# A change to a kernel

A Trainium2 kernel in raw Bass. Each change is traced through the code before it is run; then its result is given, and at the end why.

## The inputs

From the reference program:

~~~python
kernel_name = 'mk_seq_postln_d2_jaxref_r8_0f54eb'
~~~

The reference program's inputs, by name, type and shape:

~~~text
L0_attn_x: float32 [1, 2048, 128]
L0_attn_W_dkv: float32 [128, 32]
L0_attn_W_uk: float32 [32, 512]
L0_attn_W_uv: float32 [32, 512]
L0_attn_W_dq: float32 [128, 64]
L0_attn_W_uq: float32 [64, 512]
L0_attn_W_qr: float32 [64, 256]
L0_attn_W_kr: float32 [128, 32]
L0_attn_W_out: float32 [512, 128]
L0_attn_idx_wq: float32 [128, 256]
L0_attn_idx_wk: float32 [128, 64]
L0_attn_idx_w: float32 [4]
L0_attn_raw_delta: float32 [16]
L0_ffn_w_router: float32 [128, 32]
L0_ffn_w_gate: float32 [32, 128, 128]
L0_ffn_w_up: float32 [32, 128, 128]
L0_ffn_w_down: float32 [32, 128, 128]
L1_attn_gate_W: float32 [1152, 128]
L1_attn_value_W: float32 [128, 128]
L1_attn_gamma: float32 [128]
L1_attn_beta: float32 [128]
L1_ffn_Wg: float32 [8, 128]
L1_ffn_W1: float32 [8, 128, 88]
L1_ffn_W3: float32 [8, 128, 88]
L1_ffn_W2: float32 [8, 88, 128]
L1_ffn_Ws1: float32 [128, 176]
L1_ffn_Ws3: float32 [128, 176]
L1_ffn_Ws2: float32 [176, 128]
~~~

## The kernel

This version passes the check below. Parts that the changes do not touch are left out, as marked.

~~~python
from contextlib import ExitStack
import numpy as np
import concourse.bass as bass
from concourse import mybir
F32 = mybir.dt.float32
U32 = mybir.dt.uint32
ALU = mybir.AluOpType
ACT = mybir.ActivationFunctionType
P = 128
L = 2048
D = 128
NT = L // P
CKV, CQ = 32, 64
NH, DH, DR = 8, 64, 32
HALF = DR // 2
NIH = 4
KTS, LW = 96, 64
NSEL = KTS - LW
SCALE = (DH + DR) ** -0.5
ROPE_BASE = 10000.0
QB = 16
NB = P // QB
GPB = 4
NG = NB * GPB
WIN = QB + LW
NS = P + WIN
PAD = LW
BIG = 1.0e30
LOW = -3.0e38
E0, C0 = 32, 80
NSLOT = E0 * C0
EG = 4
NEG = E0 // EG
SHIFTS = (0, -32, -16, -4, -1, 1, 4, 16, 32)
NGATE = len(SHIFTS)
ROLL = 32
E1, H1 = 8, 88
NHC = E1 + 2
CH = 512
NCH = L // CH
TPC = CH // P
LN_EPS = 1e-5
SUM_EPS = 1e-20
def keys_of(t):
    return P if t == 0 else P * t + LW
def chunks_of(t):
    return -(-keys_of(t) // CH)
def chunk_base(t):
    return sum(chunks_of(u) for u in range(t))
C_ID = 0
C_MASK = C_ID + P
C_MASK0 = C_MASK + NS
C_IM = C_MASK0 + NS
C_IM0 = C_IM + P
C_TRI = C_IM0 + P
C_IOTA = C_TRI + P
C_RA = C_IOTA + E0
C_RB = C_RA + NSEL
C_RC = C_RB + NSEL
C_ONES = C_RC + NSEL
C_EPS = C_ONES + P
C_PI = C_EPS + 1
C_N = C_PI + 1
def shape_constants():
# ... lines 65 to 71 left out
    local = (w[None, :] >= ql[:, None] + 1) & (w[None, :] <= ql[:, None] + LW)
    first = np.broadcast_to(w[None, :] < LW, (P, WIN))
    for base, loc in ((C_MASK, local), (C_MASK0, first)):
        c[:, base:base + P] = np.where(sel, 0, BIG)
        c[:, base + P:base + NS] = np.where(loc, 0, BIG)
# ... lines 77 to 100 left out
    tab = tab.reshape(NT, P, 6, HALF).transpose(1, 2, 0, 3)
    return c, np.ascontiguousarray(tab.reshape(P, 6 * NT * HALF)).astype(np.float32)
def program(nc, dram, out):
    with ExitStack() as ctx:
        def sb(name, shape, dt=F32):
            return ctx.enter_context(nc.sbuf_tensor(name, shape, dt))
        def sem(name):
            return ctx.enter_context(nc.semaphore(name))
        key_rows = nc.dram_tensor("key_rows", (L, P), F32, kind="Internal").ap()
        val_rows_h = nc.dram_tensor("val_rows", (PAD + L, CKV), F32, kind="Internal")
        val_rows = val_rows_h.ap()
        xslots = nc.dram_tensor("xslots", (NSLOT, D), F32, kind="Internal").ap()
        yslots = nc.dram_tensor("yslots", (NSLOT, D), F32, kind="Internal").ap()
# ... lines 114 to 134 left out
        w_i = sb("w_i", [P, NIH])
        w_router = sb("w_router", [P, E0])
        kiT = sb("kiT", [P, L])
        qiT = sb("qiT", [P, 2, L])
        cq_region = sb("cq_region", [P, L])
        cqT = cq_region[0:CQ, :]
        klocT = sb("klocT", [P, PAD + L])
        kmu = sb("kmu", [P, NT, DR])
        G = sb("G", [P, 2, NG, P])
        grow = G[:, 1, 0:NT, :]
        lrow = G[:, 1, NT:2 * NT, :]
        idxf = sb("idxf", [P, NSEL], U32)
        idx = sb("idx", [P, 2, NG], U32)
        R = sb("R", [P, 2, NIH, CH])
        SC = sb("SC", [P, 2, L])
        top = sb("top", [P, 4, 8])
        QF = sb("QF", [P, NH, P])
        qe = sb("qe", [P, NH, 2, HALF])
        qmu = sb("qmu", [P, NH, 2, HALF])
        qt = sb("qt", [P, 4, NH * 2, HALF])
        Q = sb("Q", [P, 2, P, NH])
        KT = sb("KT", [P, 2, GPB, P])
        S = sb("S", [P, 2, NS])
        PR = sb("PR", [P, 3, 2 * P])
        PT = sb("PT", [P, 2, 2 * P])
        V = sb("V", [WIN, 2, NB, CKV])
        ot_region = sb("ot_region", [P, 2 * NB * QB * NH])
        OT = ot_region[0:CKV, :].rearrange("p (a b q h) -> p a b q h", a=2, b=NB, q=QB)
# ... lines 163 to 171 left out
        r8 = sb("r8", [P, 8])
        r8i = sb("r8i", [P, 8], U32)
        rex = sb("rex", [P, E0])
        rlog = sb("rlog", [P, E0])
# ... lines 176 to 179 left out
        gm = sb("gm", [P, NT])
        slot_in = sb("slot_in", [P, NT], U32)
        slot_out = sb("slot_out", [P, NT], U32)
        zrow = sb("zrow", [P, 5 * P])
        w_value = kiT[:, 0:D]
# ... lines 185 to 192 left out
        psK = ctx.enter_context(nc.psum_tensor("psK", [P, CH], F32))
        psX = ctx.enter_context(nc.psum_tensor("psX", [P, CH], F32))
        psS = ctx.enter_context(nc.psum_tensor("psS", [P, CH], F32))
        psP = ctx.enter_context(nc.psum_tensor("psP", [P, CH], F32))
        psO = ctx.enter_context(nc.psum_tensor("psO", [P, CH], F32))
        psI = [ctx.enter_context(nc.psum_tensor(f"psI{i}", [P, CH], F32)) for i in range(2)]
        psM = ctx.enter_context(nc.psum_tensor("psM", [P, CH], F32))
        PX = psX[:, 0:P]
        names = """ld_cst ld_x ld_w ld_raw ld_late zeroed z_ready zslots kv_mm
            w_mm w_cp kproj kproj_cp lat_row mu_row key_l mu lrot kr_out val_out lT lT_cp rope rope_a
            i_mm i_relu comb im topk idx_ready q_mm q_a q_e q_chain qf_a q_t q_cp
            k_t k_ev s_mm s_min p_exp p_t p_cp pv orec p_nrm o_cp v_ld
            y_mm y_add bn ln_a x1_n x1d x1_t x1_cp lg_mm lg_e rt_a rt cum_mm lg_cp rte plc slots_ready ld_l1""".split()
        s = {n: sem("s_" + n) for n in names}
        s_we = [sem(f"s_we{i}") for i in range(2)]
        s_sct = [sem(f"s_sct{i}") for i in range(4)]
        s_g = [[sem(f"s_g{i}_{b}") for b in range(NB)] for i in range(2)]
        CHUNKS = L // CH
        N0, N1 = -3 * NB, NT * NB + NB + NB
        def load_experts(sp, k):
            for i, w in enumerate(("w_gate", "w_up", "w_down")):
                sp.dma_start(w_ex[:, k % 2, i, :, :],
                             dram[w][EG * k:EG * (k + 1)].rearrange("e h f -> h e f")).then_inc(s_we[k % 2], 16)
        def scatter(pool, t):
            pool.wait_ge(s["slots_ready"], t + 1)
            pool.indirect_dma_start(
                xslots, bass.IndirectOffsetOnAxis(ap=slot_in[:, t:t + 1], axis=0), x1[:, t % 4, :], None,
                bounds_check=NSLOT - 1, oob_is_err=False).then_inc(s_sct[t % 4], 16)
        with nc.Block() as block:
            @block.sync
            def _(sp):
# ... lines 224 to 253 left out
                for t in range(NT):
                    if t >= 2:
                        sp.wait_ge(s["pv"], NB * (t - 1))
                    if t == 0:
                        for b in range(4):
                            sp.dma_start(V[:, 0, b, :], val_rows[PAD:PAD + WIN, :]).then_inc(s["v_ld"], 16)
                        src = bass.AP(val_rows_h, 4 * QB * CKV, [[CKV, WIN], [QB * CKV, NB - 4], [1, CKV]])
                        sp.dma_start(V[:, 0, 4:, :], src).then_inc(s["v_ld"], 16)
                    else:
                        src = bass.AP(val_rows_h, P * t * CKV, [[CKV, WIN], [QB * CKV, NB], [1, CKV]])
                        sp.wait_ge(s["v_ld"], 16 * (4 + t))
                        sp.dma_start(V[:, t % 2, :, :], src).then_inc(s["v_ld"], 16)
                sp.wait_ge(s["i_relu"], 4 * chunk_base(NT))
                sp.dma_start(w_value, dram["value_W"]).then_inc(s["ld_l1"], 16)
                sp.dma_start(w_gates, dram["gate_W"]).then_inc(s["ld_l1"], 16)
# ... lines 269 to 284 left out
            def _(pool):
# ... lines 286 to 290 left out
                pool.wait_ge(s["kr_out"], 16)
                for t in range(NT):
                    pool.wait_ge(s["idx_ready"], t + 1)
                    if t == 1:
                        pool.wait_ge(s["lT"], NT)
                        pool.wait_ge(s["val_out"], 32)
                    for g in range(NG):
                        b = g // GPB
                        if t >= 2 and g % GPB == 0:
                            pool.wait_ge(s["pv"], NB * (t - 2) + b + 1)
                        pool.indirect_dma_start(
                            G[:, t % 2, g, :], None, key_rows,
                            bass.IndirectOffsetOnAxis(ap=idx[:, t % 2, g:g + 1], axis=0),
                        ).then_inc(s_g[t % 2][b], 16)
                    if t == 4:
                        pool.wait_ge(s["zslots"], 64)
                    if t >= 4:
                        scatter(pool, t - 4)
                for t in range(NT - 4, NT):
                    scatter(pool, t)
                for i in range(4):
                    pool.wait_ge(s_sct[i], 16 * NT // 4)
            @block.tensor
            def _(pe):
                pe.wait_ge(s["ld_w"], 16 * 7)
# ... lines 316 to 337 left out
                for j in range(2):
# ... lines 339 to 342 left out
                    mm.then_inc(s["w_mm"], 1)
                def index_pair(t, u):
                    c, pair = u // 2, u % 2
                    w = min(CH, keys_of(t) - CH * c)
                    m = 2 * chunk_base(t) + u
                    if m == 0:
                        pe.wait_ge(s["kproj_cp"], 4 * CHUNKS)
                    else:
                        pe.wait_ge(s["i_relu"], 2 * m)
                    for i in range(2):
                        lhs = qiT[64 * i:64 * i + 64, pair, P * t:P * (t + 1)]
                        pe.matmul(psI[i][:, 0:w], lhs, kiT[64 * i:64 * i + 64, CH * c:CH * c + w],
                                  start=True, stop=True).then_inc(s["i_mm"], 1)
                def q_project(t):
                    if t == 0:
                        pe.wait_ge(s["w_cp"], 3)
                        pe.wait_ge(s["kproj_cp"], 4 * CHUNKS)
                        pe.wait_ge(s["lat_row"], 4)
                        pe.wait_ge(s["mu"], 4)
                    if t >= 1:
                        pe.wait_ge(s["q_cp"], 2 * t)
                    pe.matmul(psM[:, :], cqT[:, P * t:P * (t + 1)], w_q[:, :], start=True,
                              stop=True).then_inc(s["q_mm"], 1)
                def q_transpose(t, j):
                    if j == 0:
                        pe.wait_ge(s["q_chain"], 10 * (t + 1))
                        pe.wait_ge(s["qf_a"], 3 * (t + 1))
                    else:
                        pe.wait_ge(s["q_cp"], 2 * t + 1)
                    for h in range(4):
                        mm = pe.transpose(psM[:, P * h:P * (h + 1)], QF[:, 4 * j + h, :], ident)
                    mm.then_inc(s["q_t"], 1)
                def front(n):
                    t, b = divmod(n, NB)
                    pe.wait_ge(s_g[t % 2][b], 64 * (t // 2 + 1))
                    if n >= 1:
                        pe.wait_ge(s["k_ev"], n)
                    else:
                        pe.wait_ge(s["lT_cp"], NT // 4)
                    for j in range(GPB):
                        mm = pe.transpose(psK[:, P * j:P * (j + 1)], G[:, t % 2, GPB * b + j, :], ident)
                    mm.then_inc(s["k_t"], 1)
                def scores(n):
                    t, b = divmod(n, NB)
                    pe.wait_ge(s["k_ev"], n + 1)
                    pe.wait_ge(s["q_cp"], 2 * t + 2)
                    if n >= 1:
                        pe.wait_ge(s["s_min"], n)
                    qb = Q[:, t % 2, QB * b:QB * (b + 1), :].rearrange("p q h -> p (q h)")
                    for j in range(GPB):
                        pe.matmul(psS[32 * j:32 * j + 32, 0:P], qb[:, 32 * j:32 * j + 32], KT[:, n % 2, j, :],
                                  start=True, stop=True, skip_group_check=True)
                    w0 = PAD if t == 0 and b < 4 else P * t + QB * b
                    pe.matmul(psS[:, P:NS], qb, klocT[:, w0:w0 + WIN],
                              start=True, stop=True, skip_group_check=True).then_inc(s["s_mm"], 1)
                def p_transpose(n):
                    pe.wait_ge(s["p_nrm"], n + 1)
                    if n >= 1:
                        pe.wait_ge(s["p_cp"], n)
                    for i in range(2):
                        mm = pe.transpose(psP[:, P * i:P * (i + 1)], PR[:, n % 3, P * i:P * (i + 1)], ident)
                    mm.then_inc(s["p_t"], 1)
                def weighted(n):
                    t, b = divmod(n, NB)
                    pe.wait_ge(s["p_cp"], n + 1)
                    pe.wait_ge(s["v_ld"], 16 * (5 + t))
# ... lines 409 to 419 left out
                def out_project(t):
                    pe.wait_ge(s["o_cp"], NB * (t + 1))
                    if t >= 1:
                        pe.wait_ge(s["rte"], t)
                    for h in range(NH):
                        mm = pe.matmul(PX, OT[:, t % 2, :, :, h].rearrange("p b q -> p (b q)"), w_vo[:, h, :],
                                       start=(h == 0), stop=(h == NH - 1), skip_group_check=True)
                    mm.then_inc(s["y_mm"], 1)
                def x1_transpose(t):
                    pe.wait_ge(s["x1_n"], t + 1)
                    pe.transpose(PX, x1[:, t % 4, :], ident).then_inc(s["x1_t"], 1)
                def router(t):
                    pe.wait_ge(s["x1_cp"], t + 1)
                    pe.matmul(PX[:, 0:E0], x1T[:, :], w_router[:, :], start=True, stop=True,
                              skip_group_check=True).then_inc(s["lg_mm"], 1)
                def cumulate(t):
                    pe.wait_ge(s["rt"], 5 * t + 4)
                    pe.matmul(PX[:, E0:2 * E0], cst[:, C_TRI:C_TRI + P], onehot[:, :], start=True, stop=False,
                              skip_group_check=True)
                    pe.matmul(PX[:, E0:2 * E0], ones, ohsum[:, :], start=False, stop=True,
                              skip_group_check=True).then_inc(s["cum_mm"], 1)
                for n in range(N0, N1):
                    st, b = divmod(n, NB)
                    if 0 <= n - 5 < NT * NB:
                        p_transpose(n - 5)
                    if 0 <= n - 6 < NT * NB:
                        weighted(n - 6)
                    if 0 <= n < NT * NB:
                        front(n)
                    if 0 <= n - 2 < NT * NB:
                        scores(n - 2)
                    if 0 <= st + 3 < NT and b < 2 * chunks_of(st + 3):
                        index_pair(st + 3, b)
                    if n == N0 + 1:
                        for i in range(NT // 4):
                            if i == 0:
                                pe.wait_ge(s["lrot"], 2)
                                pe.wait_ge(s["lat_row"], 4)
                                pe.wait_ge(s["zeroed"], 4)
                            if i >= 2:
                                pe.wait_ge(s["lT_cp"], i - 1)
                            for j in range(4):
                                pe.transpose([psK, psO][i % 2][:, P * j:P * (j + 1)], lrow[:, 4 * i + j, :],
                                             ident).then_inc(s["lT"], 1)
                    if 0 <= st + 1 < NT:
                        if b == 0:
                            q_project(st + 1)
                        if b == 4:
                            q_transpose(st + 1, 0)
                        if b == 5:
                            q_transpose(st + 1, 1)
                    if 0 <= st - 1 < NT and b == 7:
                        out_project(st - 1)
                    if 0 <= st - 2 < NT:
                        if b == 2:
                            x1_transpose(st - 2)
                        if b == 3:
# ... lines 477 to 480 left out
            def _(act):
# ... lines 482 to 511 left out
                for j in range(2):
                    act.wait_ge(s["w_mm"], 2 + j)
                    act.activation(w_vo[:, 4 * j:4 * j + 4, :].rearrange("p h d -> p (h d)"), psP[0:CKV, :],
                                   ACT.Copy).then_inc(s["w_cp"], 1)
                def relu_pair(t, u):
                    c, pair = u // 2, u % 2
                    w = min(CH, keys_of(t) - CH * c)
                    m = 2 * chunk_base(t) + u
                    if m // 2 >= 2:
                        act.wait_ge(s["comb"], 4 * (m // 2 - 1))
                    for i in range(2):
                        act.wait_ge(s["i_mm"], 2 * m + i + 1)
                        act.activation(R[:, (m // 2) % 2, 2 * pair + i, 0:w], psI[i][:, 0:w],
                                       ACT.Relu).then_inc(s["i_relu"], 1)
                def q_softplus(t):
                    act.wait_ge(s["q_chain"], 10 * t + 1)
                    if t >= 1:
                        act.wait_ge(s["q_t"], 2 * t)
                    act.activation(QF[:, :, 3 * DR:], psM[:, 0:NH * CKV].rearrange("p (h d) -> p h d", h=NH),
                                   ACT.Copy, scale=-SCALE).then_inc(s["qf_a"], 1)
                    act.activation(qe[:, :, :, :], qe[:, :, :, :], ACT.Exp).then_inc(s["q_e"], 1)
                    act.wait_ge(s["q_e"], 2 * t + 1)
                    act.activation(qe[:, :, :, :], qe[:, :, :, :], ACT.Ln, bias=1.0).then_inc(s["q_e"], 1)
                def q_copies(t):
                    act.wait_ge(s["q_chain"], 10 * t + 6)
                    act.activation(QF[:, :, DR:DR + HALF], QF[:, :, HALF:DR], ACT.Copy).then_inc(s["qf_a"], 1)
                    act.activation(QF[:, :, DR + HALF:2 * DR], QF[:, :, 0:HALF], ACT.Copy,
                                   scale=-1.0).then_inc(s["qf_a"], 1)
                def q_evac(t, j):
                    act.wait_ge(s["q_t"], 2 * t + j + 1)
                    if t >= 2 and j == 0:
                        act.wait_ge(s["s_mm"], NB * (t - 1))
                    act.activation(Q[:, t % 2, :, 4 * j:4 * j + 4].rearrange("p q h -> p h q"),
                                   psM[:, :].rearrange("p (h q) -> p h q", h=4), ACT.Copy).then_inc(s["q_cp"], 1)
                def exps(n):
                    act.wait_ge(s["s_min"], n + 1)
                    if n == 0:
                        act.wait_ge(s["zeroed"], 4)
                    if n >= 3:
                        act.wait_ge(s["p_t"], n - 2)
                    act.activation(PR[:, n % 3, 0:NS], S[:, n % 2, :], ACT.Exp, bias=nmin[:, n % 2:n % 2 + 1],
                                   scale=-1.0, accum_out=psumr[:, n % 4:n % 4 + 1]).then_inc(s["p_exp"], 1)
                def p_copy(n):
                    act.wait_ge(s["p_t"], n + 1)
                    if n >= 2:
                        act.wait_ge(s["pv"], n - 1)
                    act.activation(PT[:, n % 2, :], psP[:, 0:2 * P], ACT.Copy).then_inc(s["p_cp"], 1)
                def o_copy(n):
                    t, b = divmod(n, NB)
                    act.wait_ge(s["pv"], n + 1)
                    if b == 0 and t >= 2:
                        act.wait_ge(s["y_mm"], t - 1)
                    q = 32 * (n % 2)
                    act.activation(OT[:, t % 2, b, :, :].rearrange("p q h -> p (q h)"), psO[q:q + CKV, 0:P],
                                   ACT.Copy).then_inc(s["o_cp"], 1)
                def norm_scale(t):
                    act.wait_ge(s["bn"], 2 * t + 2)
                    act.activation(lnv[:, 0, 0:1], mv[:, 0, 1:2], ACT.Ln,
                                   bias=cst[:, C_EPS:C_EPS + 1]).then_inc(s["ln_a"], 1)
                    act.wait_ge(s["ln_a"], 2 * t + 1)
                    act.activation(lnv[:, 1, 0:1], lnv[:, 0, 0:1], ACT.Exp, scale=-0.5).then_inc(s["ln_a"], 1)
                def x1_copy(t):
                    act.wait_ge(s["x1_n"], t + 1)
                    act.activation(xr[:, t, :], x1[:, t % 4, :], ACT.Copy, scale=2.0).then_inc(s["x1d"], 1)
                    act.wait_ge(s["x1_t"], t + 1)
                    act.activation(x1T[:, :], PX, ACT.Copy).then_inc(s["x1_cp"], 1)
                def gate_exp(t):
                    act.wait_ge(s["rt"], 5 * t + 1)
                    act.activation(rex[:, :], rlog[:, :], ACT.Exp, bias=rsm[:, 0:1],
                                   accum_out=rsm[:, 1:2]).then_inc(s["lg_e"], 1)
                for n in range(N0, N1):
                    st, b = divmod(n, NB)
                    if 0 <= n - 7 < NT * NB:
                        o_copy(n - 7)
                    if 0 <= n - 5 < NT * NB:
                        p_copy(n - 5)
                    ri, bi = divmod(n - 1, NB)
                    if 0 <= ri + 3 < NT and bi < 2 * chunks_of(ri + 3):
                        relu_pair(ri + 3, bi)
                    if 0 <= n - 3 < NT * NB:
                        exps(n - 3)
                    if n == N0 + 1:
                        for i in range(NT // 4):
                            act.wait_ge(s["lT"], 4 * i + 4)
                            act.activation(klocT[:, PAD + CH * i:PAD + CH * (i + 1)], [psK, psO][i % 2][:, :],
                                           ACT.Copy).then_inc(s["lT_cp"], 1)
                    if 0 <= st + 1 < NT:
                        if b == 1:
                            q_softplus(st + 1)
                        if b == 3:
                            q_copies(st + 1)
                        if b == 5:
                            q_evac(st + 1, 0)
                        if b == 6:
# ... lines 606 to 614 left out
            def _(dve):
                rope = [0]
                def link(ins):
                    rope[0] += 1
                    ins.then_inc(s["rope"], 1)
                    dve.wait_ge(s["rope"], rope[0])
# ... lines 621 to 646 left out
                for h in range(2):
                    dve.wait_ge(s["kv_mm"], h + 1)
                    kr = [psS, psM][h][:, :].rearrange("p (t d) -> p t d", d=64)[:, :, 0:DR]
                    dve.tensor_scalar(kmu[:, 8 * h:8 * h + 8, :], kr, 30.0, None, ALU.min).then_inc(s["mu"], 1)
                for h in range(2):
                    dve.wait_ge(s["key_l"], 2 * h + 2)
                    dve.wait_ge(s["lat_row"], 4)
                    m = kmu[:, 8 * h:8 * h + 8, :]
                    kr = [psS, psM][h][:, :].rearrange("p (t d) -> p t d", d=64)[:, :, 0:DR]
                    dve.tensor_tensor(m, m, kr, ALU.max).then_inc(s["mu"], 1)
                dve.wait_ge(s["mu"], 4)
                for i in range(3):
# ... lines 659 to 661 left out
                for i, (a, b, op) in enumerate(((m1, m2, ALU.subtract), (m2, m1, ALU.add))):
# ... lines 663 to 666 left out
                    dve.wait_ge(s["lrot"], i + 1)
                def combine(t, c):
                    w = min(CH, keys_of(t) - CH * c)
                    m = chunk_base(t) + c
                    dst = SC[:, t % 2, CH * c:CH * c + w]
                    if c == 0 and t >= 2:
                        dve.wait_ge(s["topk"], 12 * (t - 1))
                    dve.wait_ge(s["i_relu"], 4 * (m + 1))
                    dve.tensor_scalar(dst, R[:, m % 2, 0, 0:w], w_i[:, 0:1], None, ALU.mult).then_inc(s["comb"], 1)
                    for h in range(1, NIH):
                        dve.wait_ge(s["comb"], 4 * m + h)
                        dve.scalar_tensor_tensor(out=dst, in0=R[:, m % 2, h, 0:w], scalar=w_i[:, h:h + 1], in1=dst,
                                                 op0=ALU.mult, op1=ALU.add).then_inc(s["comb"], 1)
                def index_mask(t):
                    dve.wait_ge(s["comb"], 4 * chunk_base(t + 1))
                    lo = keys_of(t) - P
                    m = C_IM0 if t == 0 else C_IM
                    dst = SC[:, t % 2, lo:lo + P]
                    dve.tensor_tensor(dst, dst, cst[:, m:m + P], ALU.add).then_inc(s["im"], 1)
                def topk_step(t, k):
                    r, what = divmod(k, 3)
                    a = SC[:, t % 2, 0:keys_of(t)]
                    if k == 0:
                        dve.wait_ge(s["im"], t + 1)
                    if k > 0:
                        dve.wait_ge(s["topk"], 12 * t + k)
                    if k == 11:
                        if t >= 2:
                            for b in range(NB):
                                dve.wait_ge(s_g[t % 2][b], 64 * (t // 2))
                        dve.transpose(idx[:, t % 2, :], idxf[:, :]).then_inc(s["topk"], 1)
                        dve.wait_ge(s["topk"], 12 * t + 12)
                        dve.sem_inc(s["idx_ready"], 1)
                        return
                    if what == 0:
                        ins = dve.max(out=top[:, r, :], in_=a)
                    elif what == 1:
                        ins = dve.max_index(out=idxf[:, 8 * r:8 * r + 8], in_max=top[:, r, :], in_values=a)
                    else:
                        ins = dve.match_replace(out=a, in_to_replace=top[:, r, :], in_values=a, imm_value=LOW)
                    ins.then_inc(s["topk"], 1)
                def q_min(t):
                    dve.wait_ge(s["q_mm"], t + 1)
                    if t >= 1:
                        dve.wait_ge(s["q_chain"], 10 * t)
                    dve.tensor_scalar(qe[:, :, :, :], psM[:, NH * CKV:].rearrange("p (h k f) -> p h k f", h=NH, k=2),
                                      30.0, None, ALU.min).then_inc(s["q_chain"], 1)
                def q_rotate(t, part):
                    base = 10 * t
                    if part == 0:
                        dve.wait_ge(s["q_e"], 2 * t + 2)
                        dve.wait_ge(s["qf_a"], 3 * t + 1)
                        dve.tensor_tensor(qmu[:, :, :, :], qe[:, :, :, :],
                                          psM[:, NH * CKV:].rearrange("p (h k f) -> p h k f", h=NH, k=2),
                                          ALU.max).then_inc(s["q_chain"], 1)
                        dve.wait_ge(s["q_chain"], base + 2)
                    mu2d = qmu[:, :, :, :].rearrange("p h k f -> p (h k) f")
                    for k in (2 * part, 2 * part + 1):
                        dve.tensor_tensor(qt[:, k, :, :], mu2d,
                                          rot[:, k:k + 1, t, :].to_broadcast([P, NH * 2, HALF]),
                                          ALU.mult).then_inc(s["q_chain"], 1)
                    dve.wait_ge(s["q_chain"], base + (4 if part == 0 else 8))
                    tc = qt[:, 2 * part, :, :].rearrange("p (h k) f -> p h k f", k=2)
                    ts = qt[:, 2 * part + 1, :, :].rearrange("p (h k) f -> p h k f", k=2)
# ... lines 731 to 737 left out
                def k_rotate(n):
                    dve.wait_ge(s["k_t"], n + 1)
                    if n >= 2:
                        dve.wait_ge(s["s_mm"], n - 1)
                    dve.tensor_tensor(KT[:, n % 2, :, :].rearrange("p g (a i) -> p (g a) i", i=NSEL),
                                      psK[:, :].rearrange("p (g i) -> p g i", i=NSEL),
                                      rank_tab[:, None, :].to_broadcast([P, 4 * GPB, NSEL]),
                                      ALU.mult).then_inc(s["k_ev"], 1)
                def s_minimum(n):
                    t, b = divmod(n, NB)
                    dve.wait_ge(s["s_mm"], n + 1)
                    if n >= 2:
                        dve.wait_ge(s["p_exp"], n - 1)
                    m = C_MASK0 if t == 0 and b < 4 else C_MASK
                    dve.tensor_tensor_reduce(out=S[:, n % 2, :], in0=psS[:, 0:NS], in1=cst[:, m:m + NS],
                                             scale=1.0, scalar=3.0e38, op0=ALU.add, op1=ALU.min,
                                             accum_out=nmin[:, n % 2:n % 2 + 1]).then_inc(s["s_min"], 1)
                def p_norm(n):
                    dve.wait_ge(s["p_exp"], n + 1)
                    dve.reciprocal(rinv[:, n % 2:n % 2 + 1], psumr[:, n % 4:n % 4 + 1]).then_inc(s["orec"], 1)
                    dve.wait_ge(s["orec"], n + 1)
                    pr = PR[:, n % 3, 0:NS]
                    dve.tensor_scalar(pr, pr, rinv[:, n % 2:n % 2 + 1], None, ALU.mult).then_inc(s["p_nrm"], 1)
                def add_and_stats(t):
                    dve.wait_ge(s["y_mm"], t + 1)
                    dve.tensor_tensor(xa[:, :], PX, xr[:, t, :], ALU.add).then_inc(s["y_add"], 1)
                    dve.wait_ge(s["y_add"], t + 1)
                    dve.bn_stats(out=stats[:, 0, :], in_=xa[:, :]).then_inc(s["bn"], 1)
                    dve.wait_ge(s["bn"], 2 * t + 1)
                    dve.bn_aggr(out=mv[:, 0, :], in_=stats[:, 0, :]).then_inc(s["bn"], 1)
                def normalize(t):
                    dve.wait_ge(s["ln_a"], 2 * t + 2)
                    if t >= 4:
                        dve.wait_ge(s_sct[t % 4], 16 * (t // 4))
                        dve.wait_ge(s["x1d"], t - 3)
                        dve.wait_ge(s["x1_cp"], t - 3)
                    dve.tensor_scalar(x1[:, t % 4, :], xa[:, :], mv[:, 0, 0:1], lnv[:, 1, 0:1], ALU.subtract,
                                      ALU.mult).then_inc(s["x1_n"], 1)
                def route(t):
                    dve.wait_ge(s["lg_mm"], t + 1)
                    if t >= 1:
                        dve.wait_ge(s["lg_e"], t)
                    dve.tensor_copy(rlog[:, :], PX[:, 0:E0]).then_inc(s["lg_cp"], 1)
                    dve.wait_ge(s["lg_cp"], t + 1)
                    dve.max(out=r8[:, :], in_=rlog[:, :]).then_inc(s["rt_a"], 1)
                    dve.wait_ge(s["rt_a"], 4 * t + 1)
                    dve.tensor_scalar(rsm[:, 0:1], r8[:, 0:1], -1.0, None, ALU.mult).then_inc(s["rt"], 1)
                    dve.max_index(out=r8i[:, :], in_max=r8[:, :], in_values=rlog[:, :]).then_inc(s["rt"], 1)
                    dve.wait_ge(s["rt"], 5 * t + 2)
                    dve.tensor_copy(rsm[:, 2:3], r8i[:, 0:1]).then_inc(s["rt"], 1)
                    dve.wait_ge(s["rt"], 5 * t + 3)
                    dve.tensor_scalar(onehot[:, :], cst[:, C_IOTA:C_IOTA + E0], rsm[:, 2:3], None,
                                      ALU.is_equal).then_inc(s["rt"], 1)
                def place(t):
                    dve.wait_ge(s["cum_mm"], t + 1)
                    dve.tensor_tensor(ohsum[:, :], ohsum[:, :], onehot[:, :], ALU.add).then_inc(s["rt"], 1)
                    dve.tensor_tensor_reduce(out=rjunk[:, :], in0=PX[:, E0:2 * E0], in1=onehot[:, :], scale=1.0,
                                             scalar=0.0, op0=ALU.mult, op1=ALU.add,
                                             accum_out=rsm[:, 3:4]).then_inc(s["rte"], 1)
                    dve.wait_ge(s["rte"], t + 1)
                    dve.wait_ge(s["lg_e"], t + 1)
                    dve.tensor_scalar(rsm[:, 4:5], rsm[:, 3:4], float(C0), None, ALU.is_le).then_inc(s["rt_a"], 1)
                    dve.reciprocal(rsm[:, 5:6], rsm[:, 1:2]).then_inc(s["rt_a"], 1)
                    dve.scalar_tensor_tensor(out=rsm[:, 6:7], in0=rsm[:, 2:3], scalar=float(C0), in1=rsm[:, 3:4],
                                             op0=ALU.mult, op1=ALU.add).then_inc(s["rt_a"], 1)
                    dve.wait_ge(s["rt_a"], 4 * t + 4)
                    dve.tensor_tensor(gm[:, t:t + 1], rsm[:, 5:6], rsm[:, 4:5], ALU.mult).then_inc(s["plc"], 1)
                    dve.tensor_scalar(rsm[:, 7:8], rsm[:, 4:5], -2.0 * NSLOT, 2.0 * NSLOT - 1.0, ALU.mult,
                                      ALU.add).then_inc(s["plc"], 1)
                    dve.tensor_scalar(slot_out[:, t:t + 1], rsm[:, 6:7], -1.0, float(NSLOT - 1), ALU.add,
                                      ALU.min).then_inc(s["plc"], 1)
                    dve.wait_ge(s["plc"], 3 * (t + 1))
                    dve.tensor_tensor(slot_in[:, t:t + 1], rsm[:, 6:7], rsm[:, 7:8],
                                      ALU.add).then_inc(s["slots_ready"], 1)
                for n in range(N0, N1):
                    st, b = divmod(n, NB)
                    if 0 <= n - 1 < NT * NB:
                        k_rotate(n - 1)
# ... lines 816 to 823 left out
                            q_rotate(st + 1, 0)
                        if b == 3:
                            q_rotate(st + 1, 1)
                    if 0 <= st - 2 < NT:
                        if b == 0:
                            add_and_stats(st - 2)
                        if b == 1:
                            normalize(st - 2)
                        if b == 4:
                            route(st - 2)
                        if b == 6:
                            place(st - 2)
                    for t in (st + 2, st + 3):
                        for c in range(chunks_of(t) if 0 <= t < NT else 0):
                            if (t - 3) * NB + 2 * c + 3 == n:
                                combine(t, c)
                                if c == chunks_of(t) - 1:
                                    index_mask(t)
                    if 0 <= st + 2 < NT and 1 <= b < 7:
                        topk_step(st + 2, 2 * b - 2)
                        topk_step(st + 2, 2 * b - 1)
        flat = G[:, :, :, :].rearrange("p a g n -> p (a g n)")
        strips = {}
        for region, view, parts in (
                ("G", flat, (("x2", NT * D), ("x2T", L), ("vT", L + 2 * ROLL), ("acc", CH), ("tmp", CH), ("mvs", 64))),
                ("R", R[:, :, :, :].rearrange("p a h n -> p (a h n)"), (("yg", NT * D), ("sig", 4 * CH))),
                ("SC", SC[:, :, :].rearrange("p a n -> p (a n)"),
                 (("xb", 2 * EG * D), ("xbT", 2 * EG * C0), ("hid", EG * C0), ("sil", EG * C0), ("yb", 2 * EG * D))),
                ("Q", Q[:, :, :, :].rearrange("p a q h -> p (a q h)"), (("x3", 2 * CH), ("x3T", 2 * CH))),
                ("OT", ot_region[:, :], (("sl", 2 * CH), ("hd", 2 * CH))),
                ("KT", KT[:, :, :, :].rearrange("p a g n -> p (a g n)"), (("n1", CH), ("s2", CH))),
                ("QF", QF[:, :, :].rearrange("p h n -> p (h n)"), (("accf", CH), ("res", CH))),
                ("PT", PT[:, :, :].rearrange("p a n -> p (a n)"), (("tmpP", CH),)),
                ("PR", PR[:, :, :].rearrange("p a n -> p (a n)"), (("accP", CH),))):
            at = 0
            for name, size in parts:
                strips[name] = view[:, at:at + size]
                at += size
            assert at <= view.shape[1], (region, at)
        second_part(nc, dram, out, ctx, sem, strips, dict(
            cst=cst, ident=ident, xr=xr, gm=gm, slot_out=slot_out, w_ex=w_ex, s_we=s_we, load_experts=load_experts,
            w_value=w_value, w_gates=w_gates, w_up=w_up, w_down=w_down, gamma=gamma, beta=beta, w_g8=w_g8,
            xslots=xslots, yslots=yslots, banks=[psK, psX, psI[0], psI[1], psS, psP, psO, psM]))
def second_part(nc, dram, out, ctx, sem, m, k):
# ... lines 868 to 871 left out
    GC = EG * C0
# ... lines 873 to 889 left out
    def sb(name, shape, dt=F32):
        return ctx.enter_context(nc.sbuf_tensor(name, shape, dt))
# ... lines 892 to 898 left out
    t8 = sb("t8", [P, TPC, 8])
    t8i = sb("t8i", [P, TPC, 8], U32)
    t8f = sb("t8f", [P, TPC, 8])
    oh = sb("oh", [P, 2, TPC, E1])
# ... lines 903 to 913 left out
    POOL_GATES = (2, 5, 8)
    NPG = len(POOL_GATES)
    DVE_GATES = tuple(i for i in range(NGATE) if i not in POOL_GATES)
    NDG = len(DVE_GATES)
    ORDER = (E1, E1 + 1) + tuple(range(E1))
    with nc.Block() as block:
# ... lines 920 to 936 left out
        def _(pool):
# ... lines 938 to 941 left out
            for t in range(NT):
                pool.indirect_dma_start(yg[:, t, :], None, k["yslots"],
                                        bass.IndirectOffsetOnAxis(ap=k["slot_out"][:, t:t + 1], axis=0)
                                        ).then_inc(s_yg[t // TPC], 16)
            done = [0]
            def root(n_stats):
                pool.wait_ge(s["ln"], n_stats)
                pool.tensor_scalar(rstd[:, :], mv[:, :, 1], LN_EPS, None, ALU.add).then_inc(s["pool_r"], 1)
                done[0] += 1
                pool.wait_ge(s["pool_r"], done[0])
                pool.tensor_tensor(rstd[:, :], rstd[:, :], half[:, :], ALU.pow).then_inc(s["pool_r"], 1)
                done[0] += 1
# ... lines 954 to 961 left out
            for j in range(-1, NCH):
                if j + 1 < NCH:
                    c = j + 1
                    for i, g in enumerate(POOL_GATES):
# ... lines 966 to 969 left out
                        if i == 0:
                            if c >= 1:
                                pool.wait_ge(s["acc_done"], c)
                            pool.tensor_tensor(accP, v, sig[:, n % 4, :], ALU.mult).then_inc(s["prodP"], 1)
                        else:
                            pool.wait_ge(s["prodP"], base + 2 * i - 1)
                            pool.tensor_tensor(tmpP, v, sig[:, n % 4, :], ALU.mult).then_inc(s["prodP"], 1)
# ... lines 977 to 1007 left out
            def expert_down(g):
                pe.wait_ge(s["hid"], g + 1)
                if g >= 2:
                    pe.wait_ge(s["y_cp"], g - 1)
                for e in range(EG):
                    mm = pe.matmul(bank[4 + g % 2][0:C0, D * e:D * (e + 1)], hid[:, C0 * e:C0 * (e + 1)],
                                   w_ex[:, g % 2, 2, e, :], start=True, stop=True, skip_group_check=True)
                mm.then_inc(s["y_mm"], 1)
# ... lines 1016 to 1029 left out
            def gates(c):
                for g in range(NGATE):
                    n = NGATE * c + g
                    if n == 0:
                        pe.wait_ge(s["x2_cp"], NCH)
                    if n >= 2:
                        pe.wait_ge(s["sig"], n - 1)
                    if g == 0 and c >= 1:
                        pe.wait_ge(s["x3_cp"], c)
                        pe.wait_ge(s["rt"], 14 * c - 12)
                    pe.matmul(bank[n % 2][:, :], w_gates[:, D * g:D * (g + 1)], x2T[:, CH * c:CH * (c + 1)],
                              start=True, stop=True).then_inc(s["gt_mm"], 1)
            def mixed_transpose(c):
                pe.wait_ge(s["acc_done"], c + 1)
                pe.wait_ge(s["sig"], NGATE * (c + 1))
                for t in range(TPC):
                    mm = pe.transpose(bank[0][:, P * t:P * (t + 1)], acc[:, P * t:P * (t + 1)], ident)
                mm.then_inc(s["o_t"], 1)
            def x3_transpose(c):
                pe.wait_ge(s["lnc"], 10 * (c + 1))
                for t in range(TPC):
                    mm = pe.transpose(bank[0][:, P * t:P * (t + 1)], x3[:, c % 2, t, :], ident)
                mm.then_inc(s["x3_t"], 1)
            def route_logits(c):
                pe.wait_ge(s["x3_cp"], c + 1)
                for t in range(TPC):
                    mm = pe.matmul(bank[1][:, E1 * t:E1 * (t + 1)], x3T[:, c % 2, P * t:P * (t + 1)], w_g8,
                                   start=True, stop=True, skip_group_check=True)
                mm.then_inc(s["lg_mm"], 1)
            def ffn_up(c, i):
                n = NHC * c + i
                if n == 0:
                    pe.wait_ge(s["v_cp"], NCH)
                if n >= 2:
                    pe.wait_ge(s["sl"], n - 1)
                    pe.wait_ge(s["hd"], n - 1)
                e = ORDER[i]
                pe.matmul(bank[2 + 2 * (n % 2)][0:H1, :], w_up[:, 0, e, :], x3T[:, c % 2, :], start=True,
                          stop=True).then_inc(s["h_mm"], 1)
                pe.matmul(bank[3 + 2 * (n % 2)][0:H1, :], w_up[:, 1, e, :], x3T[:, c % 2, :], start=True,
                          stop=True).then_inc(s["g_mm"], 1)
# ... lines 1071 to 1145 left out
        def _(dve):
# ... lines 1147 to 1178 left out
            def statistics(src, after):
                after()
                for i in range(TPC):
                    dve.bn_stats(out=stt[:, i, :], in_=src(i)).then_inc(s["ln"], 1)
                    lnn[0] += 1
                for i in range(TPC):
                    dve.wait_ge(s["ln"], lnn[0] - TPC + i + 1)
                    dve.bn_aggr(out=mv[:, i, :], in_=stt[:, i, :]).then_inc(s["ln"], 1)
                lnn[0] += TPC
            def wait_root():
                pooln[0] += 2
                dve.wait_ge(s["pool_r"], pooln[0])
# ... lines 1191 to 1207 left out
            def mix_sum(c):
                dve.wait_ge(s["prodP"], (2 * NPG - 1) * (c + 1))
                dve.tensor_tensor(acc, acc, accP, ALU.add).then_inc(s["acc_done"], 1)
            def norm1(c):
                statistics(lambda i: bank[0][:, P * i:P * (i + 1)], lambda: dve.wait_ge(s["o_t"], c + 1))
# ... lines 1213 to 1225 left out
            def norm3(c):
                wait_root()
                for i in range(TPC):
                    dve.tensor_scalar(x3[:, c % 2, i, :], s2[:, i, :], mv[:, i, 0:1], rstd[:, i:i + 1],
                                      ALU.subtract, ALU.mult).then_inc(s["lnc"], 1)
            def x3_copy(c):
                dve.wait_ge(s["x3_t"], c + 1)
                dve.tensor_copy(x3T[:, c % 2, :], bank[0][:, :]).then_inc(s["x3_cp"], 1)
            def route_max(c):
                b = 14 * c
                dve.wait_ge(s["lg_mm"], c + 1)
                l4 = bank[1][:, 0:TPC * E1].rearrange("p (t e) -> p t e", t=TPC)
                dve.tensor_reduce(lmax[:, :], l4, mybir.AxisListType.X, ALU.max).then_inc(s["rt"], 1)
                dve.wait_ge(s["rt"], b + 1)
                dve.tensor_tensor(lg[:, :, :], l4, lmax[:, :, None].to_broadcast([P, TPC, E1]),
                                  ALU.subtract).then_inc(s["rt"], 1)
# ... lines 1242 to 1308 left out
            def finish(c):
                dve.wait_ge(s["dacc"], 9 * (c + 1))
                statistics(lambda i: accf[:, i, :], lambda: None)
                wait_root()
                if c >= 1:
                    dve.wait_ge(s_out[(c - 1) % 2], 16 * ((c - 1) // 2 + 1))
                for i in range(TPC):
                    ins = dve.tensor_scalar(res[:, i, :], accf[:, i, :], mv[:, i, 0:1], rstd[:, i:i + 1],
                                            ALU.subtract, ALU.mult)
                ins.then_inc(s["fin"], 1)
# ... lines 1319 to 1344 left out
def wait_product(act, s, n, dve_gates, pool_gates):
    c, g = divmod(n, NGATE)
    if g in pool_gates:
        i = pool_gates.index(g)
        act.wait_ge(s["prodP"], (2 * len(pool_gates) - 1) * c + max(2 * i, 1))
    else:
        i = dve_gates.index(g)
        act.wait_ge(s["prod"], (2 * len(dve_gates) - 1) * c + max(2 * i, 1))
def kernel(**inputs):
    import concourse.bacc as _bacc
    from concourse.bass_utils import run_bass_kernel_spmd as _run
    def a(name):
        return np.asarray(inputs[name])
# ... lines 1358 to 1360 left out
    def heads(w, rows):
        return np.ascontiguousarray(w.reshape(rows, NH, DH).transpose(2, 1, 0))
    arrays = {
        "cst": consts,
        "tab": tables,
        "raw": np.concatenate([np.tile(raw, (P, 1)), np.tile(raw, P // HALF)[:, None]], 1),
# ... lines 1367 to 1370 left out
        "idx_w": np.tile(a("L0_attn_idx_w"), (P, 1)),
# ... lines 1372 to 1385 left out
        "gamma": np.tile(a("L1_attn_gamma"), (P, 1)),
        "beta": np.tile(a("L1_attn_beta"), (P, 1)),
# ... lines 1388 to 1397 left out
    dram = {n: nc.dram_tensor(f"in_{n}", v.shape, F32, kind="ExternalInput").ap() for n, v in arrays.items()}
    out = nc.dram_tensor("out_0", (L, D), F32, kind="ExternalOutput").ap()
# ... lines 1400 to 1403 left out
~~~

## The check

Each version is built for the chip and then run in the instruction-level simulator with its race detector on. The run must end, and the outputs must be finite and agree with the reference within bounds. A version can fail by a data race, a semaphore race, a deadlock, NaN or inf, wrong values, a read of memory that it has not written, or a refusal by the build. The simulator fills memory that was never written with NaN and refuses most reads of bytes that still belong to an earlier tile. The race detector takes semaphore waits and drains, with what follows from them, as order. Queue order serves between TensorE's matmuls and transposes, except in the row-tile case below; on another engine it does not order a compute instruction's write after an earlier compute instruction's read, whatever the distance. It also counts as data races, when nothing orders them, two engines on one PSUM bank and 32-partition quadrant, reads included; two matmuls from different row tiles of one tiling mode into one bank and quadrant; and two Pool instructions in which different Q7 cores both read or both write the same 16 partitions, the cores being counted from each operand's start partition. A wait on an engine's compute instruction covers its earlier compute instructions. Most reads of SBUF or PSUM bytes last written under another tensor's name are refused, padding included.

## Change 1, to the kernel above

~~~diff
--- before.py
+++ after.py
@@ -47,6 +47,51 @@
     return -(-keys_of(t) // CH)
 def chunk_base(t):
     return sum(chunks_of(u) for u in range(t))
+N0, N1 = -2 * NB, NT * NB + 2 * NB
+INDEX_END = NB * (NT - 2) - 6
+TOP_STEPS = 12
+def index_plan():
+    items = [("sum", 0, c) for c in range(chunks_of(0))]
+    for t in range(NT):
+        nxt = chunks_of(t + 1) if t + 1 < NT else 0
+        at = [TOP_STEPS if t == 0 else (c + 1) * TOP_STEPS // (nxt + 1) for c in range(nxt)]
+        for k in range(TOP_STEPS):
+            items.append(("top", t, k))
+            items += [("sum", t + 1, c) for c in range(nxt) if at[c] == k + 1]
+    def cost(item):
+        kind, t, i = item
+        if kind == "sum":
+            return (3 * 1.16 + 0.7) * min(CH, keys_of(t) - CH * i) / 1000 + 0.2
+        return (1.04 * keys_of(t) / 1000 + 0.07) if i < TOP_STEPS - 1 else 0.1
+    other = (0.7, 0.6, 1.6, 1.3, 0.5, 0.0, 0.7, 0.0)
+    def lay(level):
+        plan, done_at, n, left = {}, {}, N0 + 2, 0.0
+        for item in items:
+            m = chunk_base(item[1]) + item[2]
+            while left <= 0 or (item[0] == "sum" and m >= 2 and n < done_at[m - 2] + 2):
+                n += 1
+                left = min(left, 0.0) + max(0.0, level - (1.2 if n >= 3 else 0.0) - (other[n % NB] if n >= -NB else 0.0))
+            plan.setdefault(n, []).append(item)
+            if item[0] == "sum":
+                done_at[m] = n
+            left -= cost(item)
+        return plan, done_at, n
+    level = 2.0
+    while lay(level)[2] > INDEX_END:
+        level += 0.02
+    plan, done_at, _ = lay(level)
+    pairs = {}
+    for t in range(NT):
+        for c in range(chunks_of(t)):
+            m = chunk_base(t) + c
+            last = done_at[m] - 2
+            first = max(last - 1, done_at[m - 2] if m >= 2 else N0)
+            for u, n in ((0, first), (1, last)):
+                pairs.setdefault(n, []).append((t, 2 * c + u))
+    for t in range(1, NT):
+        ready = max(n for n, its in plan.items() if ("top", t, TOP_STEPS - 1) in its)
+        assert ready < NB * (t - 1) or t <= 2, (t, ready)
+    return pairs, plan
 C_ID = 0
 C_MASK = C_ID + P
 C_MASK0 = C_MASK + NS
@@ -144,7 +189,7 @@
         grow = G[:, 1, 0:NT, :]
         lrow = G[:, 1, NT:2 * NT, :]
         idxf = sb("idxf", [P, NSEL], U32)
-        idx = sb("idx", [P, 2, NG], U32)
+        idx = sb("idx", [P, NT, NG], U32)
         R = sb("R", [P, 2, NIH, CH])
         SC = sb("SC", [P, 2, L])
         top = sb("top", [P, 4, 8])
@@ -208,7 +253,7 @@
         s_sct = [sem(f"s_sct{i}") for i in range(4)]
         s_g = [[sem(f"s_g{i}_{b}") for b in range(NB)] for i in range(2)]
         CHUNKS = L // CH
-        N0, N1 = -3 * NB, NT * NB + NB + NB
+        index_pairs, index_steps = index_plan()
         def load_experts(sp, k):
             for i, w in enumerate(("w_gate", "w_up", "w_down")):
                 sp.dma_start(w_ex[:, k % 2, i, :, :],
@@ -300,7 +345,7 @@
                             pool.wait_ge(s["pv"], NB * (t - 2) + b + 1)
                         pool.indirect_dma_start(
                             G[:, t % 2, g, :], None, key_rows,
-                            bass.IndirectOffsetOnAxis(ap=idx[:, t % 2, g:g + 1], axis=0),
+                            bass.IndirectOffsetOnAxis(ap=idx[:, t, g:g + 1], axis=0),
                         ).then_inc(s_g[t % 2][b], 16)
                     if t == 4:
                         pool.wait_ge(s["zslots"], 64)
@@ -448,8 +493,8 @@
                         front(n)
                     if 0 <= n - 2 < NT * NB:
                         scores(n - 2)
-                    if 0 <= st + 3 < NT and b < 2 * chunks_of(st + 3):
-                        index_pair(st + 3, b)
+                    for t, u in index_pairs.get(n, ()):
+                        index_pair(t, u)
                     if n == N0 + 1:
                         for i in range(NT // 4):
                             if i == 0:
@@ -585,9 +630,8 @@
                         o_copy(n - 7)
                     if 0 <= n - 5 < NT * NB:
                         p_copy(n - 5)
-                    ri, bi = divmod(n - 1, NB)
-                    if 0 <= ri + 3 < NT and bi < 2 * chunks_of(ri + 3):
-                        relu_pair(ri + 3, bi)
+                    for t, u in index_pairs.get(n - 1, ()):
+                        relu_pair(t, u)
                     if 0 <= n - 3 < NT * NB:
                         exps(n - 3)
                     if n == N0 + 1:
@@ -691,10 +735,7 @@
                     if k > 0:
                         dve.wait_ge(s["topk"], 12 * t + k)
                     if k == 11:
-                        if t >= 2:
-                            for b in range(NB):
-                                dve.wait_ge(s_g[t % 2][b], 64 * (t // 2))
-                        dve.transpose(idx[:, t % 2, :], idxf[:, :]).then_inc(s["topk"], 1)
+                        dve.transpose(idx[:, t, :], idxf[:, :]).then_inc(s["topk"], 1)
                         dve.wait_ge(s["topk"], 12 * t + 12)
                         dve.sem_inc(s["idx_ready"], 1)
                         return
@@ -833,15 +874,13 @@
                             route(st - 2)
                         if b == 6:
                             place(st - 2)
-                    for t in (st + 2, st + 3):
-                        for c in range(chunks_of(t) if 0 <= t < NT else 0):
-                            if (t - 3) * NB + 2 * c + 3 == n:
-                                combine(t, c)
-                                if c == chunks_of(t) - 1:
-                                    index_mask(t)
-                    if 0 <= st + 2 < NT and 1 <= b < 7:
-                        topk_step(st + 2, 2 * b - 2)
-                        topk_step(st + 2, 2 * b - 1)
+                    for kind, t, i in index_steps.get(n, ()):
+                        if kind == "sum":
+                            combine(t, i)
+                            if i == chunks_of(t) - 1:
+                                index_mask(t)
+                        else:
+                            topk_step(t, i)
         flat = G[:, :, :, :].rearrange("p a g n -> p (a g n)")
         strips = {}
         for region, view, parts in (
~~~

### Trace

1. The diff, hunk by hunk.
 - Hunk 1 adds module-level `N0, N1 = -16, 144`, `INDEX_END = 8*14-6 = 106` and `index_plan()`, which returns `pairs` (PE/ACT schedule) and `plan` (DVE schedule).
 - Hunk 2 widens `idx` from [P,2,32] to [P,16,32] U32.
 - Hunk 3 drops the local `N0 = -24` and calls `index_plan()`.
 - Hunk 4 makes the gathers read `idx[:, t, g]`.
 - Hunk 5 makes PE issue `index_pair` from `index_pairs.get(n)` (psI0/psI1, `i_mm`, waits on `i_relu`).
 - Hunk 6 makes ACT issue `relu_pair` from `index_pairs.get(n - 1)` (R, `i_relu`).
 - Hunk 7 removes the `s_g` waits before the index transpose, which now writes `idx[:, t, :]`.
 - Hunk 8 makes DVE walk `index_steps` (`comb`, `im`, `topk`, SC, R).

2. `idx`. `NG = NB*GPB = 32`, so a partition grows from 256 to 2048 bytes, +1792. Growth is small and the full SBUF total cannot be formed from the printed lines. Each `idx[:, t, :]` is written once by `dve.transpose`, then `topk >= 12t+12`, then `idx_ready`. Pool waits `idx_ready >= t+1`. The removed `s_g` waits guarded reuse of slot t%2; with one slot per t no write follows an earlier gather's read. Closed by `sb("idx", [P, NT, NG], U32)`.

3. Order within DVE. Does interleaving break `topk`, `top`, `idxf` or SC? Items list the sums in rising chunk number and the top steps in rising (t,k). For nxt = 4 the sums follow steps 2, 4, 7, 9; for nxt = 1 with t >= 1, step 6. SC for t+1 uses the other slot, and `combine` at c == 0 waits `topk >= 12*(t-1)`, which is the end of t-2. `top` and `idxf` are reused only after `dve.wait_ge(s["topk"], 12 * t + 12)`. These close.

4. The level. `keys_of` sums to 128 + 15360 + 960 = 16448. Top cost: 11*1.04*16.448 + 176*0.07 + 1.6 = about 202.1. Sum cost: 4.18*16.448 + 40*0.2 = about 76.8. Total is about 278.8. Slots run from -13 to 106, which is 120 slots. Deductions are 104*1.2 = 124.8 and `other` about 78.5. So 120*level must exceed about 482, giving a level just above 4.01. At level 3.07 the budget is only about 165, so the search cannot stop there. The loop ends at 4.02 or somewhat above.

5. Does the planner's assert fire? The last t ends by 106, under 112. t = 14 ends roughly 11 slots earlier, near 95, under 104. t = 13 ends near 81, under 96. Earlier tiles are cheaper and finish with more margin. The assert does not refuse the build.

6. First trips of `lay(4.02)`. Start: n = -14, left = 0.
 - ("sum",0,0): `left <= 0` moves n to -13 and left to 4.02. Cost 4.18*0.128+0.2 = 0.735, so `done_at[0] = -13` and left is 3.285.
 - ("top",0,0..10): 11*0.203 = 2.234, left 1.05. ("top",0,11): 0.1, left 0.95. All at n = -13.
 - ("sum",1,0): m = 1, so the spacing condition `m >= 2` does not apply, and left 0.95 > 0. It is placed at n = -13 too: `done_at[1] = -13`. Any level above about 3.07 gives this.

7. Pairs from those values.
 - m = 0: last = -13-2 = -15, first = max(-16, N0) = -16.
 - m = 1: last = -15, first = max(-16, N0) = -16, again because `m >= 2` is false.
 - Hence `pairs[-16] = [(0,0), (1,0)]` and `pairs[-15] = [(0,1), (1,1)]`.
 The sequence on PE becomes (0,0), (1,0), (0,1), (1,1). Does `index_pair` tolerate that order?

8. PE at n = -16. `index_pair(0,0)` has m = 0, waits `kproj_cp >= 16`, and raises `i_mm` to 2. Next `index_pair(1,0)`: `chunk_base(1) = 1`, so m = 2*1+0 = 2, and it executes `pe.wait_ge(s["i_relu"], 2 * m)`, which is `i_relu >= 4`. Pair (0,1), whose relus would supply counts 3 and 4, is issued by PE only at n = -15.

9. ACT side. At n = -15, `index_pairs.get(-16)` yields `relu_pair(0,0)`: waits `i_mm >= 1` and `>= 2`, raising `i_relu` to 2. Then `relu_pair(1,0)`: m = 2, m//2 = 1, so no `comb` wait; it waits `i_mm >= 2*2+0+1 = 5`. `i_mm` stands at 2. PE holds for `i_relu` 4 and ACT holds for `i_mm` 5. Neither is reachable.

10. Could another instruction raise either semaphore? `combine` waits `i_relu >= 4*(m+1)`, and the sync queue waits `4 * chunk_base(NT)` = 160 = 40 chunks times 4, exactly what the `relu_pair` calls supply. There is no spare count. DVE meanwhile stops in `combine(0,0)` at `i_relu >= 4`, and Pool at `idx_ready >= 1`. Engine queues do not skip a wait, so the stall is permanent on every schedule.

11. Remaining places. For m >= 2, `first` is at least `done_at[m-2]` and `last` at least equals it, so relu at first+1 comes after the needed combine. Two pairs in one steady-state n would also be dangerous: ACT's `p_copy(n-4)` at n+1 needs a transpose that PE issues only at its own n+1, while PE waits for the relu of the first pair. Later sums are mostly two or more slots apart, so this is only possible, and it comes later. The key transposes at `N0 + 1` = -15 sit after the stuck pair on PE. The omitted setup lines do not alter the cycle.

12. Weighing. The buffer changes (`idx`, the removed `s_g` waits) hold. The planner puts chunks 0 and 1 into the same DVE slot, so their pairs interleave as (0,0), (1,0), (0,1), (1,1), while both waits count pairs in strict order. PE and ACT should stop at the very first loop iterations with `i_relu` = 2 and `i_mm` = 2. The forecast is a deadlock, before any output value or race in the main loop matters.

Verdict before the run: it deadlocks (chance of passing: 3 in 100).

### Result

The version deadlocked.

~~~text
DeadlockException: Deadlock detected!
simulate(): machine quiescent with 51 timeline(s) still parked — deadlock:
  core 0 I-162: parked on SemWait { wait: SyncWait { sync_type: semaphore, id: 129, ant_name: Some("s_idx_ready"), wait_mode: sem_ge_imm, wait_value: Some(1), wait_reg: None }, receive_overhead_ns: 8 }
  core 0 I-1966: parked on SemWait { wait: SyncWait { sync_type: semaphore, id: 125, ant_name: Some("s_i_relu"), wait_mode: sem_ge_imm, wait_value: Some(4), wait_reg: None }, receive_overhead_ns: 29 }
  core 0 I-6093: parked on SemWait { wait: SyncWait { sync_type: semaphore, id: 124, ant_name: Some("s_i_mm"), wait_mode: sem_ge_imm, wait_value: Some(5), wait_reg: None }, receive_overhead_ns: 8 }
[cut]
~~~

## Trying a fix

Steps 7 to 9 found it: `s_i_relu` at 4 is the wait of `index_pair(1,0)`, or of `combine(0,0)`, and `s_i_mm` at 5 that of `relu_pair(1,0)`. The repair gives each chunk two `n` of its own in `lay`; reordering alone would leave two pairs at -15, before the `lT` transposes.

~~~diff
--- before.py
+++ after.py
@@ -69,5 +69,5 @@
         for item in items:
             m = chunk_base(item[1]) + item[2]
-            while left <= 0 or (item[0] == "sum" and m >= 2 and n < done_at[m - 2] + 2):
+            while left <= 0 or (item[0] == "sum" and m >= 1 and n < done_at[m - 1] + 2):
                 n += 1
                 left = min(left, 0.0) + max(0.0, level - (1.2 if n >= 3 else 0.0) - (other[n % NB] if n >= -NB else 0.0))
~~~

Sums now lie at least two `n` apart, so the pairs of chunk m sit at `done_at[m] - 3` and `done_at[m] - 2`: in order, one per `n`, starting at -16. Each relu follows the combine two chunks back. The early gaps cost budget; the level should settle near 4.2, with tile 14 ready near 96, under 104, so the assert should hold. The wider `idx` and unseen lines remain the main risk. Chance of passing: 82 in 100.

The patched version passed the check.

The pass bears out that two `n` per chunk end the stall; the patched version was not run on a chip. The patch cures the fault: at most one pair now falls in each `n`, in counting order. It gives up sums in the same or in neighbouring slots, so early slots may keep unused budget. The `first` line of `index_plan`, with the key-transpose blocks, might have been another place to mend. The level near 4.2 remains an estimate.

## Why change 1 failed

A wait for a count can end only if the instructions that supply the count do not stand behind it on their own queue, or behind a wait that depends on it. The rule follows from in-order queues and the code's semaphore arithmetic. Before the change, `b < 2 * chunks_of(st + 3)` gave each pair its own `n`, in counting order.

A chip would hang too: the Trainium skill's page on debugging hangs names unsatisfiable semaphore waits as a cause.

The trace in hindsight. The forecast was right. Steps 7 to 9 decided it: the pair order, then the counts of 2 against the awaited 4 and 5. The message prints the awaited values; the counts of 2 follow from the code. Step 8 passes `kproj_cp >= 16`, whose increments are left out; the message supports it, since the parked waits lie beyond it.

Step 11 names a second hazard, two pairs in one n with `p_copy` ahead of the relus. The failing run stopped before reaching it (not run). The patched version does not have it: chunks lie at least two slots apart, so no n holds two pairs. Step 11 also places the key transposes after the stuck pair, but does not see that they would close a further cycle if two pairs stayed at -15 once the pair order was mended.

To carry over. When a planner replaces a fixed schedule but the waits still count items in strict order, lay out the first items by hand and check that each engine's list keeps that order when two items share a slot. Then check what each engine issues between the items of one slot.
